# A change to a kernel

A Trainium2 kernel in raw Bass. Each change is traced through the code before it is run; then its result is given, and at the end why.

## The inputs

The reference program's inputs, by name, type and shape:

~~~text
x: float32 [2, 1024, 256]
cond_1024: float32 [2, 256]
L0_cond_weight: float32 [1, 256, 256, 1]
L0_ffn_weight: float32 [256, 256]
L0_ffn_aux_weight1: float32 [256, 256]
L0_ffn_aux_weight2: float32 [256, 256]
L0_ffn_bias: float32 [256]
L1_cond_Wq1: float32 [256, 256]
L1_cond_bq1: float32 [256]
L1_cond_Wq2: float32 [256, 256]
L1_cond_bq2: float32 [256]
L1_cond_Wk1: float32 [256, 256]
L1_cond_bk1: float32 [256]
L1_cond_Wk2: float32 [256, 256]
L1_cond_bk2: float32 [256]
L1_cond_Wv: float32 [512, 256]
L1_cond_bv: float32 [256]
L1_cond_alpha: float32 []
L1_ffn_clip_x: float32 [1]
L1_ffn_clip_down: float32 [1]
L1_ffn_w_gate: float32 [704, 256]
L1_ffn_w_up: float32 [704, 256]
L1_ffn_w_down: float32 [256, 704]
~~~

## The kernel

This version passes the check below. Parts that the changes do not touch are left out, as marked.

~~~python
import math
from contextlib import ExitStack
import concourse.bass as bass
from concourse import mybir
P = 128
B, L, D, I = 2, 1024, 256, 704
DC = D // P
NQ = L // D
TOK = B * L
NT = TOK // P
TPB = L // P
HALF = 512
NH = TOK // HALF
NG = NH
IF = I // P
IREST = I - IF * P
IC = IF + 1
QMAX = 127.0
MAGIC = 1.5 * 2.0 ** 23
MIX_SCALE = 1.0 / math.sqrt(D)
ATT_SCALE = 1.0 / math.sqrt(D)
F32 = mybir.dt.float32
F32R = mybir.dt.float32r
BF16 = mybir.dt.bfloat16
ALU = mybir.AluOpType
ACT = mybir.ActivationFunctionType
X_AXIS = mybir.AxisListType.X
R_MAX = bass.bass_isa.ReduceOp.max
# ... lines 29 to 45 left out
def build_block(nc, x, cond, mix_w, l0_w, l0_a1, l0_a2, l0_bias, wq1, bq1, wq2, bq2, wk1, bk1, wk2, bk2,
# ... lines 47 to 49 left out
    def misc_reads(item):
        return sum(i[0] not in ("query", "value", "rank") for i in misc_order[:misc_at[item] + 1])
    units = [(i, tp * L) for tp in range(B) for i in range(IF)] + [(IF, 0)]
    NU = len(units)
    POOL_UNITS = [1, 3, 5, 7, 9]
    ROWS_FIRST = 4
    WARM0 = 30
    AHEAD = 1
    def units_upto(u, on_pool):
        return sum((v in POOL_UNITS) == on_pool for v in range(u + 1))
    def sums(u):
        return 3 if u == 0 else 2 * (u + 1)
# ... lines 62 to 70 left out
    def upto(piece, stage, engine):
        return sum(q[stage] == engine for q in pieces[:pieces.index(piece) + 1])
    with ExitStack() as ctx:
        def sb(name, shape, dt, scope=ctx):
            return scope.enter_context(nc.sbuf_tensor(name, shape, dt))
        def sem(name):
            return ctx.enter_context(nc.semaphore(name))
        ident = sb("ident", [P, P], F32)
        identb = sb("identb", [P, P], BF16)
        ones = sb("ones", [P, P], F32)
# ... lines 81 to 86 left out
        VW = D + 2
# ... lines 88 to 102 left out
        gus = sb("gus", [P, 12], F32)
        x1T = sb("x1T", [P, NH, DC, HALF], F32)
        with ExitStack() as scope:
            xn = sb("xn", [P, B, DC, NQ * D], F32, scope)
        with ExitStack() as scope:
            yst = sb("yst", [P, NH, DC, HALF], F32, scope)
        prob = sb("prob", [P, 2, L], F32)
        pth = sb("pth", [P, 2, TPB, P], F32R)
# ... lines 111 to 114 left out
        with ExitStack() as scope:
            wl = sb("wl", [P, DC, D], F32, scope)
            wmix = sb("wmix", [P, B, DC, D], F32, scope)
            wf = sb("wf", [P, DC, D], F32, scope)
            a1 = sb("a1", [P, DC, D], F32, scope)
            a2 = sb("a2", [P, DC, D], F32, scope)
            wq2s = sb("wq2s", [P, DC, D], F32, scope)
            wk2s = sb("wk2s", [P, DC, D], F32, scope)
            wq1s = sb("wq1s", [P, DC, D], F32, scope)
            wk1s = sb("wk1s", [P, DC, D], F32, scope)
        a1T, wfT = x1T[:, NH - 1, :, 0:D], x1T[:, NH - 1, :, D:2 * D]
        a12 = a1
        wqT, wkT = wf, wl
        with ExitStack() as scope:
            wgn = sb("wgn", [P, IC, D], F32, scope)
            wun = sb("wun", [P, IC, D], F32, scope)
            wdn = sb("wdn", [P, DC, I], F32, scope)
            w8g = sb("w8g", [P, IC * D], BF16, scope)
        w8 = [w8g] + [wgn[:, k * IC // 2:(k + 1) * IC // 2, :].bitcast(BF16).rearrange("p a b -> p (a b)")
                      for k in range(2)]
        sb("hold_weights", [P, 2 * IC * D + DC * I + IC * D // 2], F32)
        with ExitStack() as scope:
            xh = sb("xh", [P, B, DC, NQ * D], F32R, scope)
            xl = sb("xl", [P, B, DC, NQ * D], F32R, scope)
            x1h = sb("x1h", [P, B, DC, L], F32R, scope)
            x1l = sb("x1l", [P, B, DC, L], F32R, scope)
            vh = sb("vh", [P, NT, D], F32R, scope)
            vl = sb("vl", [P, NT, D], F32R, scope)
            with ExitStack() as inner:
                wTh = sb("wTh", [P, B, DC, D], F32R, inner)
                wTl = sb("wTl", [P, B, DC, D], F32R, inner)
                mh = sb("mh", [P, DC, D], F32R, inner)
                ml = sb("ml", [P, DC, D], F32R, inner)
            with ExitStack() as inner:
                ptl = sb("ptl", [P, 2, TPB, P], F32R, inner)
        with ExitStack() as scope:
            hid = sb("hid", [P, IF, TOK], F32, scope)
            hidr = sb("hidr", [P, L], F32, scope)
            hq = sb("hq", [P, IF, TOK], BF16, scope)
            hqr = sb("hqr", [P, L], BF16, scope)
            xq = sb("xq", [P, DC, TOK], BF16, scope)
            sil = sb("sil", [P, 4, L], F32, scope)
            upc = sb("upc", [P, 2, L], F32, scope)
        ps = ctx.enter_context(nc.psum_tensor("ps", [P, 8, HALF], F32))
        MISC = 7
        own_bank = {("out", NT - 1): 6, ("down", 0): 4, ("down", 1): 5, ("up", 1): 7}
        def attended(j):
            return ps[:, 6, (j % 2) * D:(j % 2 + 1) * D] if j < NT - 1 else ps[:, 3, 0:D]
        def probT_bank(j, a):
            return a + (4 if j < NT - 1 else 0)
        EARLY_V = 12
        cs = {}
        at = 0
        for name, n in (("ss", 4), ("s2", 4), ("rt", 4), ("r0", 4), ("t0", 4), ("dn", 4), ("ucol", 2), ("wbcol", 2),
                        ("q1", 4), ("prod", 4), ("bb", 2), ("bb0", 1), ("za", 2), ("zn", 2), ("ea", 2), ("se", 2),
                        ("re", 2), ("nap", 2), ("coef", 2), ("xs", 8), ("xsum", 4), ("vx", 4), ("vc", 4),
                        ("rcol", 4), ("ew", 2), ("sg", 2), ("sg127", 2), ("mx", 2), ("m2", 2), ("nb", 2), ("ls", 4),
                        ("rl", 2), ("am", 1), ("ama", 1), ("sx", 1), ("ix", 1), ("hm", 1), ("hma", 1), ("hs", 1),
                        ("ih", 1), ("dsc", 2), ("junk", 1)):
            cs[name] = (at, n)
            at += n
        assert at <= 160
        def col(name, i=0, n=1):
            a = cs[name][0] + i
            return small[:, a:a + n]
        def flat(t):
            return t.rearrange("p a b -> p (a b)")
        ld_rows, ld_scal, ld_y, ld_mix = sem("ld_rows"), sem("ld_scal"), sem("ld_y"), sem("ld_mix")
        ld_x = [[sem(f"ld_x{b}{c}") for c in range(DC)] for b in range(B)]
        ld_a1, ld_a2, ld_wf = sem("ld_a1"), sem("ld_a2"), sem("ld_wf")
        ld_qk, ld_v, ld_q1, ld_ffn = sem("ld_qk"), sem("ld_v"), sem("ld_q1"), sem("ld_ffn")
        zeroed, ident_ready, ones_ready = sem("zeroed"), sem("ident_ready"), sem("ones_ready")
        rowsT_ps, cols_ready = sem("rowsT_ps"), sem("cols_ready")
        v_ready, ss_ready, s2_ready, rt_ready, w_ready = (sem("v_ready"), sem("ss_ready"), sem("s2_ready"),
                                                          sem("rt_ready"), sem("w_ready"))
        wT_ps, wTh_ready, wTl_ready = sem("wT_ps"), sem("wTh_ready"), sem("wTl_ready")
        xh_ready, xl_ready, xl1_ready = sem("xh_ready"), sem("xl_ready"), sem("xl1_ready")
        foldT_ps, a1T_ready, wfT_ready, a12_ps, a12_ready = (sem("foldT_ps"), sem("a1T_ready"), sem("wfT_ready"),
                                                            sem("a12_ps"), sem("a12_ready"))
        m_ps, mh_ready, ml_ready = sem("m_ps"), sem("mh_ready"), sem("ml_ready")
        qkT_ps, wqT_ready, wkT_ready, g_ps = sem("qkT_ps"), sem("wqT_ready"), sem("wkT_ready"), sem("g_ps")
        gh_ready, gl_ready = sem("gh_ready"), sem("gl_ready")
        vec_ps, vec_ready, a1dot_ps = sem("vec_ps"), sem("vec_ready"), sem("a1dot_ps")
        za_ready, ea_ready = sem("za_ready"), sem("ea_ready")
        wv_ready = sem("wv_ready")
        ct_ps, cth_ready, ctl_ready = sem("ct_ps"), sem("cth_ready"), sem("ctl_ready")
        xT_ps, h_ps, tanh_ready = sem("xT_ps"), sem("h_ps"), sem("tanh_ready")
        x1T_ready, x1h_ready, x1l_ready = sem("x1T_ready"), sem("x1h_ready"), sem("x1l_ready")
        q0_ps = sem("q0_ps")
        qh_ready, ql_ready = sem("qh_ready"), sem("ql_ready")
        v_ps, vh_ready, vl_ready = sem("v_ps"), sem("vh_ready"), sem("vl_ready")
        vxc_ready, rcol_ready = sem("vxc_ready"), sem("rcol_ready")
        misc_ps, misc_used = sem("misc_ps"), sem("misc_used")
        s_ps, nb_ready, p_ready = sem("s_ps"), sem("nb_ready"), sem("p_ready")
        t_ps, pth_ready, ptl_ready = sem("t_ps"), sem("pth_ready"), sem("ptl_ready")
        o_ps, o_ready = sem("o_ps"), sem("o_ready")
        sige_ready = sem("sige_ready")
        winv_ready, w8_ready = sem("winv_ready"), sem("w8_ready")
        pool_step, dve_step = sem("pool_step"), sem("dve_step")
        am_ready, ama_ready = sem("am_ready"), sem("ama_ready")
        scales_ready, xclip_ready = sem("scales_ready"), sem("xclip_ready")
        x0scaled_ready = sem("x0scaled_ready")
        ix_ready, xscaled_ready = sem("ix_ready"), sem("xscaled_ready")
        xq_ready, xq1_ready = sem("xq_ready"), sem("xq1_ready")
        gate_ps, up_ps, sil_ready, upc_ready = sem("gate_ps"), sem("up_ps"), sem("sil_ready"), sem("upc_ready")
        hid_dve, hid_pool = sem("hid_dve"), sem("hid_pool")
        hm_ready, hma_ready, ih_ready = sem("hm_ready"), sem("hma_ready"), sem("ih_ready")
        last_y_ready = sem("last_y_ready")
        scaled = {e: sem(f"scaled_{e}") for e in ("act", "pool")}
        clipped = {e: sem(f"clipped_{e}") for e in ("act", "pool")}
        hq_ready = {e: sem(f"hq_ready_{e}") for e in ("act", "pool")}
        yT_ps, yT_ready, y_ps, y_ready, stored = (sem("yT_ps"), sem("yT_ready"), sem("y_ps"), sem("y_ready"),
                                                  sem("stored"))
        def blocks(bank):
            return ps[:, bank, :].rearrange("p (c n) -> p c n", c=DC)
        def square(w):
            return w.rearrange("(c p) n -> p c n", p=P)
        def x_rows(b, c):
            return x[b].rearrange("(c p q) f -> c p (q f)", p=P, q=NQ)[c]
        def half(n):
            return slice((n % 2) * HALF, (n % 2 + 1) * HALF)
        def hidden(u):
            i, t = units[u]
            return hid[:, i, t:t + L] if i < IF else hidr[:]
        def piece_of(full, short, piece):
            n, i, count = piece[:3]
            s = slice(n * HALF, (n + 1) * HALF)
            return full[:, i:i + count, s] if i < IF else short[:, s]
        def multiplied(u):
            pool_has_it = u in POOL_UNITS
            return hid_pool if pool_has_it else hid_dve, units_upto(u, pool_has_it) + (not pool_has_it)
        block = ctx.enter_context(nc.Block())
        @block.sync
        def _(sp):
            sp.dma_start(wl[:], mix_w.rearrange("a (c p) n z -> p (a c) (n z)", p=P)).then_inc(ld_mix, 16)
            sp.dma_start(xn[:, 0, 0, :], x_rows(0, 0)).then_inc(ld_x[0][0], 16)
            sp.dma_start(a1[:], square(l0_a1)).then_inc(ld_a1, 16)
            sp.dma_start(wf[:], square(l0_w)).then_inc(ld_wf, 16)
            sp.dma_start(a2[:], square(l0_a2)).then_inc(ld_a2, 16)
            sp.dma_start(wq2s[:], square(wq2)).then_inc(ld_qk, 16)
            sp.dma_start(wk2s[:], square(wk2)).then_inc(ld_qk, 16)
            for c in range(DC):
                sp.dma_start(xn[:, 1, c, :], x_rows(1, c)).then_inc(ld_x[1][c], 16)
            sp.dma_start(wq1s[:], square(wq1)).then_inc(ld_q1, 16)
            sp.dma_start(wk1s[:], square(wk1)).then_inc(ld_q1, 16)
            sp.dma_start(wvf[:], wv.rearrange("(c p) n -> p c n", p=P)).then_inc(ld_v, 16)
            sp.wait_ge(g_ps, 1)
            sp.wait_ge(vec_ps, 1)
            for w, wn in ((w_gate, wgn), (w_up, wun)):
                sp.dma_start(wn[:, 0:IF, :], w[0:IF * P, :].rearrange("(c p) n -> p c n", p=P)).then_inc(ld_ffn, 16)
                for side in range(2):
                    sp.dma_start(wn[side * IREST:(side + 1) * IREST, IF, :], w[IF * P:I, :]).then_inc(ld_ffn, 16)
            sp.dma_start(wdn[:], w_down.rearrange("(c p) n -> p c n", p=P)).then_inc(ld_ffn, 16)
            for n in range(NH):
                b, q0 = n // 2, 2 * (n % 2)
                for oc in range(DC):
                    if n * DC + oc + 1 < NH * DC:
                        sp.wait_ge(y_ready, n * DC + oc + 1)
                    else:
                        sp.wait_ge(last_y_ready, 1)
                    sp.dma_start(out[b].rearrange("(c p q) f -> c p (q f)", p=P, q=NQ)[oc][:, q0 * D:(q0 + 2) * D],
                                 yst[:, n, oc, :]).then_inc(stored, 16)
            sp.wait_ge(stored, 16 * NH * DC)
        @block.scalar
        def _(act):
            act.dma_start(ybc[:], cond.partition_broadcast(P)).then_inc(ld_y, 16)
            act.dma_start(xn[:, 0, 1, :], x_rows(0, 1)).then_inc(ld_x[0][1], 16)
            act.wait_ge(ones_ready, 1)
            act.activation(col("junk"), ones[:, 0:1], ACT.Sqrt)
            def copy(dst, src, ready):
                act.activation(dst, src, ACT.Copy).then_inc(ready, 1)
            def row_norms():
                for k in range(0, B * DC, 2):
                    act.wait_ge(v_ready, k + 1)
                    act.activation(outT[:, 0, k * D:(k + 1) * D], wmix[:, k // DC, k % DC, :], ACT.Square,
                                   accum_out=col("ss", k)).then_inc(ss_ready, 1)
                act.wait_ge(s2_ready, 1)
                act.activation(col("rt", 0, 4), col("s2", 0, 4), ACT.Sqrt).then_inc(rt_ready, 1)
            def x_hi(b, c):
                act.wait_ge(ld_x[b][c], 16)
                copy(xh[:, b, c, :], xn[:, b, c, :], xh_ready)
            def mixT_hi(b):
                act.wait_ge(wT_ps, b + 1)
                copy(wTh[:, b], ps[:, 4 + b, :], wTh_ready)
            def mixed_hi(n):
                for c in range(DC):
                    act.wait_ge(ct_ps, n * DC + c + 1)
                    copy(cth[:, n % 2, c, :], ps[:, c, :], cth_ready)
            def layer0_out(n):
                for c in range(DC):
                    act.wait_ge(h_ps, n * DC + c + 1)
                    act.activation(x1T[:, n, c, :], ps[:, 2 + c, :], ACT.Tanh,
                                   bias=cols[:, C_BIAS + c:C_BIAS + c + 1]).then_inc(tanh_ready, 1)
                for c in range(DC):
                    act.wait_ge(x1T_ready, n * DC + c + 1)
                    copy(x1h[:, n // 2, c, half(n)], x1T[:, n, c, :], x1h_ready)
            row_norms()
            x_hi(0, 0)
            x_hi(0, 1)
            act.wait_ge(foldT_ps, 1)
            copy(a1T, blocks(6), a1T_ready)
            mixT_hi(0)
            mixT_hi(1)
            act.wait_ge(a12_ps, 1)
            copy(a12[:], blocks(2), a12_ready)
            x_hi(1, 0)
            mixed_hi(0)
# ... lines 322 to 324 left out
            act.wait_ge(m_ps, 1)
            copy(mh[:], blocks(3), mh_ready)
            act.wait_ge(qkT_ps, 1)
            copy(wqT[:], blocks(6), wqT_ready)
            layer0_out(0)
            act.wait_ge(g_ps, 1)
            copy(gh[:], ps[:, 6, :], gh_ready)
            mixed_hi(2)
            act.wait_ge(za_ready, 3)
# ... lines 334 to 340 left out
            for c in range(DC):
                copy(wvh[:, c, 0:D], wvf[:, DC + c, :], wv_ready)
            def query_hi(g, c, src):
                act.activation(xh[:, g // 2, c, half(g)], src, ACT.Identity, bias=col("ucol", c)).then_inc(qh_ready, 1)
# ... lines 345 to 349 left out
            def value_hi(v, bank):
                copy(vh[:, v, :], ps[:, bank, 0:D], vh_ready)
            def softmax(j):
                act.wait_ge(nb_ready, j + 1)
                if j >= 2:
                    act.wait_ge(t_ps, 2 * (j - 1))
                if j >= 4:
                    act.wait_ge(o_ready, j - 3)
                act.activation(prob[:, j % 2, :], ps[:, 2 * (j % 2):2 * (j % 2) + 2, :], ACT.Exp,
                               bias=col("nb", j % 2), scale=ATT_SCALE,
                               accum_out=col("ls", j % 4)).then_inc(p_ready, 1)
            def probT_hi(j):
                for a in range(2):
                    act.wait_ge(t_ps, 2 * j + a + 1)
                    if j >= 2:
                        act.wait_ge(o_ps, j - 1)
                    copy(pth[:, j % 2, a * 4:(a + 1) * 4, :], ps[:, probT_bank(j, a), :], pth_ready)
            def out_hi(j):
                act.wait_ge(misc_ps, misc_at[("out", j)] + 1)
                act.wait_ge(rcol_ready, DC)
                for c in range(DC):
                    ins = act.activation(outT[:, c, j * P:(j + 1) * P], ps[:, own_bank.get(("out", j), MISC), c * P:(c + 1) * P], ACT.Identity,
                                         bias=col("rcol", c * B + j // TPB))
                ins.then_inc(misc_used, 1)
# ... lines 374 to 405 left out
            probT_hi(NT - 2)
            probT_hi(NT - 1)
            out_hi(NT - 3)
            act.activation(col("junk"), ones[:, 0:1], ACT.Silu)
            for item in misc_order[misc_at[("out", NT - 2)]:]:
                if item[0] == "out":
                    out_hi(item[1])
                else:
                    extra_read(item)
            def round_off(dst, src, clipped, count, ready):
                act.wait_ge(clipped, count)
                act.activation(dst, src, ACT.Identity, bias=-MAGIC).then_inc(ready, 1)
            def x_round(n):
                for c in range(DC):
                    s = slice(n * HALF, (n + 1) * HALF)
                    round_off(xq[:, c, s], outT[:, c, s], xclip_ready, n * DC + c + 1, xq_ready)
            act.wait_ge(ix_ready, 1)
            t = outT[:, 1, 0:HALF]
            act.activation(t, t, ACT.Identity, scale=col("ix"), bias=MAGIC).then_inc(x0scaled_ready, 1)
            x_round(0)
            x_round(1)
            act.wait_ge(scales_ready, 1)
            def silu(u, s=slice(0, L)):
                act.activation(sil[:, u % 4, s], flat(ps[:, 4 * (u % 2):4 * (u % 2) + 2, :])[:, s], ACT.Silu,
                               scale=gus[:, units[u][0]:units[u][0] + 1]).then_inc(sil_ready, 1)
            def up_copy(u):
                m, up_row = units_upto(u, True) - 1, IC + units[u][0]
                act.wait_ge(up_ps, sums(u))
                if m >= 2:
                    act.wait_ge(hid_pool, m - 1)
                act.activation(upc[:, m % 2, :], flat(ps[:, 4 * (u % 2) + 2:4 * (u % 2) + 4, :]), ACT.Copy,
                               scale=gus[:, up_row:up_row + 1]).then_inc(upc_ready, 1)
            for u in range(NU):
                if u == 0:
                    for a in range(2):
                        act.wait_ge(gate_ps, (1, sums(0))[a])
                        silu(0, slice(a * HALF, (a + 1) * HALF))
                    continue
                act.wait_ge(gate_ps, sums(u))
                if u >= 4:
                    act.wait_ge(*multiplied(u - 4))
                silu(u)
                if u - AHEAD in POOL_UNITS:
                    up_copy(u - AHEAD)
            def rows_out(n, ocs=range(DC)):
                for oc in ocs:
                    act.wait_ge(y_ps, n * DC + oc + 1)
                    copy(yst[:, n, oc, :], ps[:, 4 + 2 * (n % 2) + oc, :], y_ready)
            act.wait_ge(ih_ready, 1)
            for what, n in piece_turns:
                for q in [q for q in pieces if q[0] == n]:
                    t = piece_of(hid, hidr, q)
                    if what == "scale" and q[3] == "act":
                        act.activation(t, t, ACT.Identity, scale=col("ih"), bias=MAGIC).then_inc(scaled["act"], 1)
                    if what == "convert" and q[4] == "act":
                        round_off(piece_of(hq, hqr, q), t, clipped["act"], upto(q, 4, "act"), hq_ready["act"])
            for n in range(NH - 1):
                rows_out(n)
            rows_out(NH - 1, [0])
        @block.vector
        def _(dve):
            steps = [0]
            def link(ins):
                steps[0] += 1
                ins.then_inc(dve_step, 1)
                dve.wait_ge(dve_step, steps[0])
            def low(dst, src, hi, ready):
                dve.tensor_tensor(dst, src, hi.bitcast(F32), ALU.subtract).then_inc(ready, 1)
            dve.memset(ones[:], 1.0).then_inc(ones_ready, 1)
            dve.wait_ge(ld_y, 16)
            dve.wait_ge(ld_mix, 16)
            for k in range(B * DC):
                dve.tensor_tensor(wmix[:, k // DC, k % DC, :], wl[:, k % DC, :], ybc[:, k // DC, :],
                                  ALU.mult).then_inc(v_ready, 1)
            for k in range(1, B * DC, 2):
                dve.wait_ge(v_ready, B * DC)
                w = wmix[:, k // DC, k % DC, :]
                dve.scalar_tensor_tensor(out=outT[:, 0, k * D:(k + 1) * D], in0=w, scalar=1.0, in1=w, op0=ALU.mult,
                                         op1=ALU.mult, accum_out=col("ss", k)).then_inc(ss_ready, 1)
            dve.wait_ge(ss_ready, B * DC)
            dve.tensor_scalar(col("s2", 0, 4), col("ss", 0, 4), MIX_SCALE * MIX_SCALE, 1e-8, ALU.mult,
                              ALU.add).then_inc(s2_ready, 1)
            dve.wait_ge(rt_ready, 1)
            link(dve.reciprocal(col("r0", 0, 4), col("rt", 0, 4)))
            link(dve.tensor_tensor(col("t0", 0, 4), col("r0", 0, 4), col("r0", 0, 4), ALU.mult))
            link(dve.tensor_tensor(col("t0", 0, 4), col("t0", 0, 4), col("s2", 0, 4), ALU.mult))
            link(dve.tensor_scalar(col("t0", 0, 4), col("t0", 0, 4), -0.5 * MIX_SCALE, 1.5 * MIX_SCALE, ALU.mult,
                                   ALU.add))
            link(dve.tensor_tensor(col("dn", 0, 4), col("r0", 0, 4), col("t0", 0, 4), ALU.mult))
            for k in range(B * DC):
                w = wmix[:, k // DC, k % DC, :]
                dve.tensor_scalar(w, w, col("dn", k), None, ALU.mult).then_inc(w_ready, 1)
            dve.wait_ge(xh_ready, 2)
            low(xl[:, 0, 1, :], xn[:, 0, 1, :], xh[:, 0, 1, :], xl_ready)
            for b in range(B):
                dve.wait_ge(wTh_ready, b + 1)
                low(flat(wTl[:, b]), ps[:, 4 + b, :], flat(wTh[:, b]), wTl_ready)
                if b == 0:
                    dve.wait_ge(foldT_ps, 2)
                    dve.tensor_copy(wfT, blocks(7)).then_inc(wfT_ready, 1)
            def mixed_lo(n):
                for c in range(DC):
                    dve.wait_ge(cth_ready, n * DC + c + 1)
                    low(ctl[:, n % 2, c, :], ps[:, c, :], cth[:, n % 2, c, :], ctl_ready)
            def layer0_add(n):
                for c in range(DC):
                    dve.wait_ge(xT_ps, n * DC + c + 1)
                    dve.wait_ge(tanh_ready, n * DC + c + 1)
                    t = x1T[:, n, c, :]
                    dve.scalar_tensor_tensor(out=t, in0=ps[:, 4 + c, :], scalar=1.0, in1=t, op0=ALU.mult,
                                             op1=ALU.add, accum_out=col("xs", n * DC + c)).then_inc(x1T_ready, 1)
# ... lines 517 to 556 left out
            def broadcast_softmax():
                dve.wait_ge(ea_ready, B)
                link(dve.tensor_scalar(col("se", 0, 2), col("ea", 0, 2), float(L), None, ALU.mult))
                link(dve.reciprocal(col("re", 0, 2), col("se", 0, 2)))
                link(dve.tensor_tensor(col("re", 0, 2), col("re", 0, 2), col("ea", 0, 2), ALU.mult))
                dve.wait_ge(ld_scal, 48)
                link(dve.tensor_scalar(col("nap", 0, 2), col("re", 0, 2), scal[:, 0:1], -1.0, ALU.mult, ALU.mult))
                link(dve.tensor_scalar(col("coef", 0, 2), col("nap", 0, 2), float(L), 1.0, ALU.mult, ALU.add))
                dve.wait_ge(sige_ready, 1)
                link(dve.tensor_scalar(col("sg", 0, 2), col("ew", 0, 2), 1.0, None, ALU.add))
                link(dve.reciprocal(col("sg", 0, 2), col("sg", 0, 2)))
                link(dve.tensor_scalar(col("sg127", 0, 2), col("sg", 0, 2), 1.0 / QMAX, None, ALU.mult))
            def rank_one_vectors():
                xs = col("xs", 0, 8).rearrange("p (b h c) -> p b h c", b=B, h=2)
                link(dve.tensor_tensor(col("xsum", 0, 4).rearrange("p (b c) -> p b c", b=B), xs[:, :, 0, :],
                                       xs[:, :, 1, :], ALU.add))
                for b in range(B):
                    into = [col(v, 0, 4).rearrange("p (c b) -> p c b", b=B)[:, :, b] for v in ("vx", "vc")]
                    dve.tensor_scalar(into[0], col("xsum", b * DC, DC), col("nap", b), None,
                                      ALU.mult).then_inc(vxc_ready, 1)
                    dve.tensor_scalar(into[1], cols[:, C_COND + b * DC:C_COND + (b + 1) * DC], col("coef", b), None,
                                      ALU.mult).then_inc(vxc_ready, 1)
            def query_lo(g, c, src):
                dve.wait_ge(qh_ready, g * DC + c + 1)
                dve.scalar_tensor_tensor(out=xl[:, g // 2, c, half(g)], in0=src, scalar=col("ucol", c),
                                         in1=xh[:, g // 2, c, half(g)].bitcast(F32), op0=ALU.add,
                                         op1=ALU.subtract).then_inc(ql_ready, 1)
# ... lines 584 to 588 left out
            def value_lo(v, bank):
                dve.wait_ge(vh_ready, v + 1)
                dve.tensor_scalar(tcol[:, v:v + 1], ps[:, bank, D:D + 1], col("bb0"), None, ALU.add)
                low(vl[:, v, :], ps[:, bank, 0:D], vh[:, v, :], vl_ready)
            def row_max(j):
                dve.wait_ge(s_ps, j + 1)
                if j >= 2:
                    dve.wait_ge(p_ready, j - 1)
                link(dve.tensor_reduce(col("mx", j % 2), flat(ps[:, 2 * (j % 2):2 * (j % 2) + 2, :]), X_AXIS, ALU.max))
                link(dve.tensor_tensor(col("m2", j % 2), col("mx", j % 2), tcol[:, j:j + 1], ALU.add))
                dve.tensor_scalar(col("nb", j % 2), col("m2", j % 2), tcol[:, j:j + 1], -ATT_SCALE, ALU.subtract,
                                  ALU.mult).then_inc(nb_ready, 1)
            def probT_lo(j):
                for a in range(2):
                    dve.wait_ge(pth_ready, 2 * j + a + 1)
                    low(flat(ptl[:, j % 2, a * 4:(a + 1) * 4, :]), ps[:, probT_bank(j, a), :],
                        flat(pth[:, j % 2, a * 4:(a + 1) * 4, :]), ptl_ready)
            def attention_out(j):
                dve.wait_ge(p_ready, j + 1)
                link(dve.reciprocal(col("rl", j % 2), col("ls", j % 4)))
                dve.wait_ge(o_ps, j + 1)
                if j >= 2:
                    dve.wait_ge(misc_ps, misc_at[("out", j - 2)] + 1)
                dve.tensor_scalar(on_s[:, j % 2, :], attended(j), col("rl", j % 2), None,
                                  ALU.mult).then_inc(o_ready, 1)
            def out_max(j):
                dve.wait_ge(misc_used, misc_reads(("out", j)))
                dve.tensor_reduce(amax[:, j:j + 1], outT[:, :, j * P:(j + 1) * P], mybir.AxisListType.XY, ALU.max,
                                  apply_absolute_value=True).then_inc(am_ready, 1)
            def ffn_weight_scales(k, part):
                dve.wait_ge(ld_ffn, 16 * 7)
                wn, at_col, n = ((wgn, 0, IC // 2), (wun, IC, IC // 2), (wdn, 2 * IC, DC // 2))[k]
                s = slice(at_col + part * n, at_col + (part + 1) * n)
                link(dve.tensor_reduce(wmax[:, s], wn[:, part * n:(part + 1) * n, :], X_AXIS, ALU.max,
                                       apply_absolute_value=True))
                link(dve.tensor_scalar(wsc[:, s], wmax[:, s], 1.0 / QMAX, None, ALU.mult))
                dve.reciprocal(winv[:, s], wsc[:, s]).then_inc(winv_ready, 1)
# ... lines 626 to 641 left out
                def extra_lo(item):
                    dve.wait_ge(misc_ps, misc_at[item] + 1)
                    if item[0] == "query":
                        query_lo(item[1], item[2], ps[:, MISC, :])
                    else:
                        value_lo(item[1], MISC)
# ... lines 648 to 673 left out
            def x_quantise(n):
                for c in range(DC):
                    t = outT[:, c, n * HALF:(n + 1) * HALF]
                    if n == 0 and c == 1:
                        dve.wait_ge(x0scaled_ready, 1)
                    elif n < 2:
                        link(dve.tensor_scalar(t, t, col("ix"), MAGIC, ALU.mult, ALU.add))
                    else:
                        dve.wait_ge(xscaled_ready, (n - 2) * DC + c + 1)
                    dve.tensor_scalar(t, t, MAGIC + QMAX, MAGIC - QMAX - 1.0, ALU.min, ALU.max).then_inc(xclip_ready, 1)
            x_quantise(0)
            dve.tensor_scalar(gus[:], wsc[:, 0:12], col("sx"), None, ALU.mult).then_inc(scales_ready, 1)
            for n in range(1, NH):
                x_quantise(n)
            dve.wait_ge(scales_ready, 1)
            def multiply(u, s=slice(0, L)):
                i, k = units[u][0], u % 2
                dve.scalar_tensor_tensor(out=hidden(u)[:, s], in0=flat(ps[:, 4 * k + 2:4 * k + 4, :])[:, s],
                                         scalar=gus[:, IC + i:IC + i + 1], in1=sil[:, u % 4, s], op0=ALU.mult,
                                         op1=ALU.mult).then_inc(hid_dve, 1)
            def hidden_max(u):
                dve.tensor_reduce(hmax[:, u:u + 1], hidden(u), X_AXIS, ALU.max,
                                  apply_absolute_value=True).then_inc(hm_ready, 1)
            due = []
            for u in range(NU):
                if u in POOL_UNITS:
                    due.append(u)
                    continue
                if u == 0:
                    for a in range(2):
                        dve.wait_ge(sil_ready, a + 1)
                        dve.wait_ge(up_ps, (1, sums(0))[a])
                        multiply(0, slice(a * HALF, (a + 1) * HALF))
                else:
                    dve.wait_ge(sil_ready, u + 2)
                    dve.wait_ge(up_ps, sums(u))
                    multiply(u)
                for v in [u] + [v for v in due if v <= u - 1]:
                    dve.wait_ge(*multiplied(v))
                    hidden_max(v)
                due = [v for v in due if v > u - 1]
            for v in due:
                dve.wait_ge(*multiplied(v))
                hidden_max(v)
            dve.wait_ge(hm_ready, NU)
            dve.tensor_reduce(col("hm"), hmax[:], X_AXIS, ALU.max).then_inc(hm_ready, 1)
            dve.wait_ge(hma_ready, 1)
            link(dve.tensor_scalar(col("hs"), col("hma"), col("sg127", 1), None, ALU.mult))
            dve.reciprocal(col("ih"), col("hs")).then_inc(ih_ready, 1)
            dve.wait_ge(ih_ready, 1)
            def down_out(n):
                for c in range(DC):
                    dve.wait_ge(yT_ps, n * DC + c + 1)
                    t = x1T[:, n, c, :]
                    dve.scalar_tensor_tensor(out=t, in0=ps[:, 2 * (n % 2) + c, :], scalar=col("dsc", c), in1=t,
                                             op0=ALU.mult, op1=ALU.add).then_inc(yT_ready, 1)
            for n in range(NH):
                for q in pieces:
                    if q[0] != n:
                        continue
                    t = piece_of(hid, hidr, q)
                    if q[3] == "dve":
                        link(dve.tensor_scalar(t, t, col("ih"), MAGIC, ALU.mult, ALU.add))
                    else:
                        dve.wait_ge(scaled[q[3]], upto(q, 3, q[3]))
                    dve.tensor_scalar(t, t, MAGIC + QMAX, MAGIC - QMAX - 1.0, ALU.min,
                                      ALU.max).then_inc(clipped[q[4]], 1)
                if n == 0:
                    link(dve.tensor_scalar(col("dsc", 0, 2), wsc[:, 12:14], col("hs"), None, ALU.mult))
                if n >= 1:
                    down_out(n - 1)
            down_out(NH - 1)
            dve.wait_ge(y_ps, NH * DC)
            dve.tensor_copy(yst[:, NH - 1, DC - 1, :], ps[:, 4 + 2 * ((NH - 1) % 2) + DC - 1, :]).then_inc(last_y_ready, 1)
        @block.gpsimd
        def _(pool):
            pool.memset(ident[:], 0.0).then_inc(zeroed, 1)
            pool.wait_ge(zeroed, 1)
            pool.affine_select(out=ident[:], in_=ident[:], compare_op=ALU.not_equal, fill=1.0, base=0,
                               pattern=[[-1, P]], channel_multiplier=1).then_inc(ident_ready, 1)
            pool.wait_ge(ident_ready, 1)
            pool.tensor_copy(identb[:], ident[:]).then_inc(ident_ready, 1)
            vectors = [(0, cond.rearrange("b (c p) -> (b c) p", p=P))]
            vectors += [(at_row, v.rearrange("(c p) -> c p", p=P)) for at_row, v in
                        ((C_BIAS, l0_bias), (C_BQ1, bq1), (C_BK1, bk1), (C_BQ2, bq2), (C_BK2, bk2), (C_BV, bv))]
            def x_lo(b, c, ready):
                pool.wait_ge(xh_ready, DC * b + c + 1)
                pool.tensor_tensor(xl[:, b, c, :], xn[:, b, c, :], xh[:, b, c, :].bitcast(F32),
                                   ALU.subtract).then_inc(ready, 1)
            for m, (at_row, v) in enumerate(vectors):
                if m == ROWS_FIRST:
                    x_lo(0, 0, xl1_ready)
                pool.dma_start(rows[at_row:at_row + v.shape[0], :], v).then_inc(ld_rows, 16)
            for n, s in enumerate((alpha, clip_x, clip_down)):
                pool.dma_start(scal[:, n:n + 1],
                               s.rearrange("(a b) -> a b", a=1).broadcast_to([P, 1])).then_inc(ld_scal, 16)
            steps = [0]
            def link(ins):
                steps[0] += 1
                ins.then_inc(pool_step, 1)
                pool.wait_ge(pool_step, steps[0])
            def x1_lo(n):
                for c in range(DC):
                    pool.wait_ge(x1h_ready, n * DC + c + 1)
                    pool.tensor_tensor(x1l[:, n // 2, c, half(n)], x1T[:, n, c, :],
                                       x1h[:, n // 2, c, half(n)].bitcast(F32), ALU.subtract).then_inc(x1l_ready, 1)
            for c in range(DC):
                x_lo(1, c, xl1_ready)
            for n in range(NH):
                x1_lo(n)
            for k, wn in enumerate((wgn, wun, wdn)):
                pool.wait_ge(winv_ready, 2 * (k + 1))
                if k == 1:
                    pool.wait_ge(w8_ready, IC)
                for i in range(IC if k < 2 else DC):
                    j = k * IC + i
                    w = wn[:, i, :]
                    link(pool.tensor_scalar(w, w, winv[:, j:j + 1], MAGIC, ALU.mult, ALU.add))
# ... lines 792 to 798 left out
            pool.wait_ge(ix_ready, 1)
            second = [(c, slice(n * HALF, (n + 1) * HALF)) for n in range(2, NH) for c in range(DC)]
            for c, s in second:
                pool.tensor_scalar(outT[:, c, s], outT[:, c, s], col("ix"), MAGIC, ALU.mult,
# ... lines 803 to 824 left out
        def _(pe):
            def square_T(bank, w):
                for i in range(DC):
                    for o in range(DC):
                        last = pe.transpose(ps[:, bank, i * D + o * P:i * D + (o + 1) * P], w[:, o, i * P:(i + 1) * P],
                                            ident[:])
                return last
            def square_mm(bank, aT, b):
                for m in range(DC):
                    for k in range(DC):
                        last = pe.matmul(ps[:, bank, m * D:(m + 1) * D], aT[:, k, m * P:(m + 1) * P], b[:, k, :],
                                         start=(k == 0), stop=(k == DC - 1))
                return last
            def keep_warm(bank, n):
                for _ in range(n):
                    pe.matmul(ps[:, bank, :], identb[:], gateT[:, 0, 0:HALF], start=True, stop=True)
            def three_passes(dst, operands, before=None):
                passes = [p for ah, al, bh, bl in operands for p in ((ah, bh), (ah, bl), (al, bh))]
                for n, (a, b) in enumerate(passes):
                    if before:
                        before(n)
                    last = pe.matmul(dst, a, b, start=(n == 0), stop=(n == len(passes) - 1))
                return last
            def mix(n):
                b, q0 = n // 2, 2 * (n % 2)
                pe.wait_ge(wTl_ready, b + 1)
                if b == 0:
                    pe.wait_ge(xl_ready, 1)
                pe.wait_ge(xl1_ready, DC * b + 1)
                for c in range(DC):
                    if n >= 1:
                        pe.wait_ge(ctl_ready, (n - 1) * DC + c + 1)
                    for k in range(2):
                        f0 = (q0 + k) * D + c * P
                        last = three_passes(ps[:, c, k * D:(k + 1) * D],
                                            [(xh[:, b, i, f0:f0 + P], xl[:, b, i, f0:f0 + P], wTh[:, b, i, :],
                                              wTl[:, b, i, :]) for i in range(DC)])
                    last.then_inc(ct_ps, 1)
            def x_T(n):
                b, q0 = n // 2, 2 * (n % 2)
                for c in range(DC):
                    if n == 0:
# ... lines 867 to 869 left out
                    for k in range(2):
                        for o in range(DC):
                            f0 = (q0 + k) * D + c * P
                            last = pe.transpose(ps[:, 4 + c, k * D + o * P:k * D + (o + 1) * P],
                                                xn[:, b, o, f0:f0 + P], ident[:])
                    last.then_inc(xT_ps, 1)
            def project(n):
                pe.wait_ge(ctl_ready, DC * (n + 1))
                if n == 0:
                    pe.wait_ge(ml_ready, 1)
                for c in range(DC):
                    if n >= 1:
                        pe.wait_ge(tanh_ready, (n - 1) * DC + c + 1)
                    three_passes(ps[:, 2 + c, :], [(mh[:, k, c * P:(c + 1) * P], ml[:, k, c * P:(c + 1) * P],
                                                    cth[:, n % 2, k, :], ctl[:, n % 2, k, :])
                                                   for k in range(DC)]).then_inc(h_ps, 1)
            pe.wait_ge(ident_ready, 1)
            for _ in range(WARM0):
                pe.transpose(ps[:, 0, 0:P], ident[:], ident[:])
            pe.wait_ge(ld_a1, 16)
            square_T(6, a1).then_inc(foldT_ps, 1)
# ... lines 891 to 903 left out
            pe.wait_ge(ld_rows, 16 * 7)
            pe.transpose(ps[:, 6, 0:16], rows[:], ident[0:16, 0:16]).then_inc(rowsT_ps, 1)
            square_mm(3, wfT, a12).then_inc(m_ps, 1)
            pe.wait_ge(ld_qk, 32)
# ... lines 908 to 937 left out
            def query(g, c, bank):
                b = g // 2
                pe.wait_ge(x1l_ready, DC * (g + 1))
                return three_passes(ps[:, bank, :], [(gh[:, k, c * P:(c + 1) * P], gl[:, k, c * P:(c + 1) * P],
                                                      x1h[:, b, k, half(g)], x1l[:, b, k, half(g)])
                                                     for k in range(DC)])
            pe.wait_ge(ctl_ready, DC * NH)
            pe.wait_ge(gl_ready, 1)
            for c in range(DC):
# ... lines 947 to 949 left out
            def value(v, bank):
                b, t = v // TPB, slice((v % TPB) * P, (v % TPB + 1) * P)
                if v % 4 == 0:
                    pe.wait_ge(x1l_ready, DC * (v // 4 + 1))
                return three_passes(ps[:, bank, 0:VW], [(x1h[:, b, k, t], x1l[:, b, k, t], wvh[:, k, :], wvl[:, k, :])
                                                        for k in range(DC)])
            def scores(j):
# ... lines 957 to 960 left out
                if j < 2:
                    pe.wait_ge(tanh_ready, DC * NH)
                else:
                    pe.wait_ge(p_ready, j - 1)
# ... lines 965 to 970 left out
            def prob_T(j):
                pe.wait_ge(p_ready, j + 1)
                for a in range(2):
                    if j == 0:
                        pe.wait_ge(vl_ready, EARLY_V)
                    elif j < NT - 1:
                        pe.wait_ge(ptl_ready, 2 * j + a - 1)
                    for k in range(4):
                        last = pe.transpose(ps[:, probT_bank(j, a), k * P:(k + 1) * P],
                                            prob[:, j % 2, (4 * a + k) * P:(4 * a + k + 1) * P], ident[:])
                    last.then_inc(t_ps, 1)
            def attend(j):
# ... lines 983 to 988 left out
                def before(n):
                    if n == 12:
                        pe.wait_ge(ptl_ready, 2 * j + 2)
# ... lines 992 to 1007 left out
            def out_T(j):
                if ("out", j) not in own_bank:
                    misc_turn(("out", j))
                pe.wait_ge(o_ready, j + 1)
                for c in range(DC):
                    last = pe.transpose(ps[:, own_bank.get(("out", j), MISC), c * P:(c + 1) * P], on_s[:, j % 2, c * P:(c + 1) * P], ident[:])
                last.then_inc(misc_ps, 1)
            def ffn_weight_T(kind, c):
                k = {"gate": 0, "up": 1, "down": 2}[kind]
                pe.wait_ge(w8_ready, {"gate": IC, "up": 2 * IC, "down": 2 * IC + DC}[kind])
                dst = ps[:, own_bank.get((kind, c), MISC), :].bitcast(BF16)
                for i in range(IC):
                    if k < 2:
                        m = P if i < IF else IREST
                        last = pe.transpose(dst[:, i * P:i * P + m], w8[k][0:m, i * D + c * P:i * D + (c + 1) * P],
                                            identb[0:m, 0:m])
                    elif i < IF:
                        last = pe.transpose(dst[:, i * P:(i + 1) * P], w8[k][:, c * I + i * P:c * I + (i + 1) * P],
                                            identb[:])
                    else:
                        pe.transpose(dst[:, i * P:(i + 1) * P], w8[k][:, (c + 1) * I - P:(c + 1) * I], identb[:])
                        last = pe.transpose(dst[0:IREST, i * P:(i + 1) * P], w8[k][:, (c + 1) * I - IREST:(c + 1) * I],
                                            identb[:])
                return last
            def do_extra(item):
                if own_bank.get(item, MISC) == MISC:
                    misc_turn(item)
                if item[0] == "query":
                    last = query(item[1], item[2], MISC)
                elif item[0] == "value":
                    last = value(item[1], MISC)
                elif item[0] == "rank":
                    last = rank_columns()
                else:
                    last = ffn_weight_T(*item)
                last.then_inc(misc_ps, 1)
            for v in range(EARLY_V):
# ... lines 1045 to 1047 left out
                if v == 2:
                    pe.wait_ge(x1T_ready, DC * NH)
                if v in (4, 8):
                    scores(v // 4 - 1)
# ... lines 1052 to 1054 left out
            def rank_columns():
                pe.wait_ge(vxc_ready, 2 * B)
                for m in range(DC):
                    for k in range(DC):
                        for n, (w, v) in enumerate(((wvf[:, DC + k, :], "vx"), (wvf[:, k, :], "vc"))):
                            last = pe.matmul(ps[:, MISC, 2 * m:2 * m + 2], w[:, m * P:(m + 1) * P], col(v, k * B, B),
                                             start=(k == 0 and n == 0), stop=(k == DC - 1 and n == 1))
                return last
# ... lines 1063 to 1096 left out
            def up_read(u):
                return (upc_ready, units_upto(u, True)) if u in POOL_UNITS else multiplied(u)
# ... lines 1099 to 1105 left out
            def gate(u):
                pe.wait_ge(sil_ready, u)
                for a in range(2):
                    ffn_half(u, 0, a)
            gate(2)
            for u in range(2, NU):
                if u + 1 < NU:
                    gate(u + 1)
                pe.wait_ge(*up_read(u - 2))
                for a in range(2):
                    ffn_half(u, 1, a)
            pe.wait_ge(sil_ready, NU)
            keep_warm(4, 36)
            def down(n):
                b = n // 2
                if n == 0:
                    pe.wait_ge(*up_read(NU - 1))
                def product(i, c):
                    dst = ps[:, 2 * (n % 2) + c, :]
                    if i < IF:
                        return pe.matmul(dst, downT[:, i, c * P:(c + 1) * P], hq[:, i, n * HALF:(n + 1) * HALF],
                                         start=(i == 0), stop=False)
                    side = slice(b * IREST, (b + 1) * IREST)
                    return pe.matmul(dst, downT[side, IF, c * P:(c + 1) * P], hqr[side, half(n)], start=False,
                                     stop=True).then_inc(yT_ps, 1)
                def piece_ready(i):
                    q = [q for q in pieces if q[:2] == (n, i)]
                    if q:
                        pe.wait_ge(hq_ready[q[0][4]], upto(q[0], 4, q[0][4]))
                if n == 0:
                    for i in range(IC):
                        piece_ready(i)
                        for c in range(DC):
                            product(i, c)
                else:
                    for c in range(DC):
                        if n >= 2:
                            pe.wait_ge(yT_ready, (n - 2) * DC + c + 1)
                        for i in range(IC):
                            if c == 0:
                                piece_ready(i)
                            product(i, c)
            def rows_back(n):
                pe.wait_ge(yT_ready, DC * (n + 1))
                for oc in range(DC):
                    if n >= 2:
                        pe.wait_ge(y_ready, (n - 2) * DC + oc + 1)
                    for k in range(2):
                        for c in range(DC):
                            s = k * D + oc * P
                            last = pe.transpose(ps[:, 4 + 2 * (n % 2) + oc, k * D + c * P:k * D + (c + 1) * P],
                                                x1T[:, n, c, s:s + P], ident[:])
                    last.then_inc(y_ps, 1)
            down(0)
            down(1)
            rows_back(0)
            down(2)
            rows_back(1)
            down(3)
            rows_back(2)
            rows_back(3)
INPUTS = ["x", "cond_1024", "L0_cond_weight", "L0_ffn_weight", "L0_ffn_aux_weight1", "L0_ffn_aux_weight2",
          "L0_ffn_bias", "L1_cond_Wq1", "L1_cond_bq1", "L1_cond_Wq2", "L1_cond_bq2", "L1_cond_Wk1", "L1_cond_bk1",
          "L1_cond_Wk2", "L1_cond_bk2", "L1_cond_Wv", "L1_cond_bv", "L1_cond_alpha", "L1_ffn_clip_x",
          "L1_ffn_clip_down", "L1_ffn_w_gate", "L1_ffn_w_up", "L1_ffn_w_down"]
def kernel(**inputs):
    import numpy as np
    import concourse.bacc as bacc
    from concourse.bass_utils import run_bass_kernel_spmd
    nc = bacc.Bacc("TRN2", target_bir_lowering=False, num_devices=1)
    arrays, args = {}, []
    for name in INPUTS:
        a = np.ascontiguousarray(inputs[name])
        if a.ndim == 0:
            a = a.reshape(1)
        arrays[f"in_{name}"] = a
        args.append(nc.dram_tensor(f"in_{name}", a.shape, mybir.dt.from_np(a.dtype), kind="ExternalInput").ap())
    args.append(nc.dram_tensor("result", (B, L, D), F32, kind="ExternalOutput").ap())
    build_block(nc, *args)
    r = run_bass_kernel_spmd(nc, [arrays], core_ids=[0])
    return r.results[0]["result"]
~~~

## The check

Each version is built for the chip and then run in the instruction-level simulator with its race detector on. The run must end, and the outputs must be finite and agree with the reference within bounds. A version can fail by a data race, a semaphore race, a deadlock, NaN or inf, wrong values, a read of memory that it has not written, or a refusal by the build. The simulator fills memory that was never written with NaN and refuses most reads of bytes that still belong to an earlier tile.

## Change 1, to the kernel above

~~~diff
--- before.py
+++ after.py
@@ -156,6 +156,7 @@
             sil = sb("sil", [P, 4, L], F32, scope)
             upc = sb("upc", [P, 2, L], F32, scope)
         ps = ctx.enter_context(nc.psum_tensor("ps", [P, 8, HALF], F32))
+        LAST_Y = 4 + 2 * ((NH - 1) % 2)
         MISC = 7
         own_bank = {("out", NT - 1): 6, ("down", 0): 4, ("down", 1): 5, ("up", 1): 7}
         def attended(j):
@@ -219,7 +220,7 @@
         gate_ps, up_ps, sil_ready, upc_ready = sem("gate_ps"), sem("up_ps"), sem("sil_ready"), sem("upc_ready")
         hid_dve, hid_pool = sem("hid_dve"), sem("hid_pool")
         hm_ready, hma_ready, ih_ready = sem("hm_ready"), sem("hma_ready"), sem("ih_ready")
-        last_y_ready = sem("last_y_ready")
+        last_y_ready = [sem(f"last_y_ready{oc}") for oc in range(DC)]
         scaled = {e: sem(f"scaled_{e}") for e in ("act", "pool")}
         clipped = {e: sem(f"clipped_{e}") for e in ("act", "pool")}
         hq_ready = {e: sem(f"hq_ready_{e}") for e in ("act", "pool")}
@@ -268,13 +269,16 @@
             for n in range(NH):
                 b, q0 = n // 2, 2 * (n % 2)
                 for oc in range(DC):
-                    if n * DC + oc + 1 < NH * DC:
+                    rows_of = out[b].rearrange("(c p q) f -> c p (q f)", p=P, q=NQ)[oc]
+                    if n < NH - 1:
                         sp.wait_ge(y_ready, n * DC + oc + 1)
-                    else:
-                        sp.wait_ge(last_y_ready, 1)
-                    sp.dma_start(out[b].rearrange("(c p q) f -> c p (q f)", p=P, q=NQ)[oc][:, q0 * D:(q0 + 2) * D],
-                                 yst[:, n, oc, :]).then_inc(stored, 16)
-            sp.wait_ge(stored, 16 * NH * DC)
+                        sp.dma_start(rows_of[:, q0 * D:(q0 + 2) * D], yst[:, n, oc, :]).then_inc(stored, 16)
+                        continue
+                    for k in range(2):
+                        sp.wait_ge(last_y_ready[oc], k + 1)
+                        sp.dma_start(rows_of[:, (q0 + k) * D:(q0 + k + 1) * D],
+                                     yst[:, n, oc, k * D:(k + 1) * D]).then_inc(stored, 16)
+            sp.wait_ge(stored, 16 * ((NH - 1) * DC + 2 * DC))
         @block.scalar
         def _(act):
             act.dma_start(ybc[:], cond.partition_broadcast(P)).then_inc(ld_y, 16)
@@ -447,8 +451,8 @@
                 silu(u)
                 if u - AHEAD in POOL_UNITS:
                     up_copy(u - AHEAD)
-            def rows_out(n, ocs=range(DC)):
-                for oc in ocs:
+            def rows_out(n):
+                for oc in range(DC):
                     act.wait_ge(y_ps, n * DC + oc + 1)
                     copy(yst[:, n, oc, :], ps[:, 4 + 2 * (n % 2) + oc, :], y_ready)
             act.wait_ge(ih_ready, 1)
@@ -461,7 +465,9 @@
                         round_off(piece_of(hq, hqr, q), t, clipped["act"], upto(q, 4, "act"), hq_ready["act"])
             for n in range(NH - 1):
                 rows_out(n)
-            rows_out(NH - 1, [0])
+            for k in range(2):
+                act.wait_ge(y_ps, (NH - 1) * DC + k + 1)
+                copy(yst[:, NH - 1, 0, k * D:(k + 1) * D], ps[:, LAST_Y, k * D:(k + 1) * D], last_y_ready[0])
         @block.vector
         def _(dve):
             steps = [0]
@@ -743,8 +749,10 @@
                 if n >= 1:
                     down_out(n - 1)
             down_out(NH - 1)
-            dve.wait_ge(y_ps, NH * DC)
-            dve.tensor_copy(yst[:, NH - 1, DC - 1, :], ps[:, 4 + 2 * ((NH - 1) % 2) + DC - 1, :]).then_inc(last_y_ready, 1)
+            for k in range(2):
+                dve.wait_ge(y_ps, (NH - 1) * DC + 2 + k + 1)
+                dve.tensor_copy(yst[:, NH - 1, 1, k * D:(k + 1) * D],
+                                ps[:, LAST_Y + 1, k * D:(k + 1) * D]).then_inc(last_y_ready[1], 1)
         @block.gpsimd
         def _(pool):
             pool.memset(ident[:], 0.0).then_inc(zeroed, 1)
@@ -1155,7 +1163,10 @@
                             s = k * D + oc * P
                             last = pe.transpose(ps[:, 4 + 2 * (n % 2) + oc, k * D + c * P:k * D + (c + 1) * P],
                                                 x1T[:, n, c, s:s + P], ident[:])
-                    last.then_inc(y_ps, 1)
+                        if n == NH - 1:
+                            last.then_inc(y_ps, 1)
+                    if n < NH - 1:
+                        last.then_inc(y_ps, 1)
             down(0)
             down(1)
             rows_back(0)
~~~

### Trace

1. Hunks in order.
   - PSUM: adds the constant `LAST_Y = 4 + 2 * ((NH - 1) % 2)`.
   - Semaphores: `last_y_ready` becomes a list of DC semaphores.
   - SP: the last row group is stored as four half-row DMAs, each waiting on `last_y_ready[oc]`. The final `stored` total changes.
   - ACT `rows_out`: the `ocs` argument goes.
   - ACT tail: two half copies from bank LAST_Y into `yst[:, NH-1, 0, ...]`.
   - DVE tail: two half copies from bank LAST_Y + 1 into `yst[:, NH-1, 1, ...]`.
   - PE `rows_back`: for n = NH-1, `y_ps` is incremented after each k instead of after each oc.

2. Constants. TOK = 2048, HALF = 512, so NH = 4, and DC = 2. LAST_Y = 4 + 2*(3 % 2) = 6. `rows_back(3)` writes `ps[:, 4 + 2 * (n % 2) + oc, ...]`, which is bank 6 for oc 0 and bank 7 for oc 1. The readers name LAST_Y and LAST_Y + 1, so the banks agree. Each half k covers columns k*256 to k*256+256. The transposes for that k fill k*256 + c*128 for c = 0, 1, which is exactly this range. No unwritten column is read.

3. Do the `y_ps` counts agree? `rows_back(0)`, `(1)` and `(2)` take the `if n < NH - 1` branch, two increments each, giving 2, 4 and 6. `rows_back(3)` increments after (oc 0, k 0) to 7, (0,1) to 8, (1,0) to 9 and (1,1) to 10. ACT waits for (NH-1)*DC + k + 1 = 7 and 8. DVE waits for 6 + 2 + k + 1 = 9 and 10. In `rows_out(n)` for n 0..2 the waits are 1..6. Only PE increments `y_ps`, and the transposes complete in program order, so every threshold means the intended half. The counts close.

4. Does `y_ready` still serve its waiters? ACT increments it in `rows_out(0..2)`, six times. PE in `rows_back(2)` waits for 1 and 2; in `rows_back(3)` it waits for (3-2)*2 + oc + 1 = 3 and 4. SP waits for up to 2*2 + 1 + 1 = 6. The seventh increment of the old version, from `rows_out(NH - 1, [0])`, was needed by SP's old `y_ready` wait for n = 3, oc = 0. That wait is gone, since n = 3 no longer enters the `n < NH - 1` branch. Nothing waits for 7.

5. Could different increments meet one `last_y_ready` wait? `last_y_ready[0]` is raised only by the two ACT copies, and `last_y_ready[1]` only by the two DVE copies. Each engine's queue is strict FIFO and each increment sits on its own copy. SP waits 1 then 2 on each. The split into two semaphores is what keeps ACT and DVE increments apart; this closes with `last_y_ready = [sem(f"last_y_ready{oc}") ...]`.

6. SP's stores. Six DMAs for n = 0..2, then four: 10 in all. The final wait is 16*(3*2 + 4) = 160, the full total, so no partial count of overlapping DMAs is relied upon. The destination for n = 3 has b = 1 and q0 = 2: columns (2+k)*256 to (3+k)*256 of `rows_of`, 256 wide, against `yst[:, 3, oc, k*256:(k+1)*256]`. The halves together cover the old [512, 1024) range. Shapes match, and the DRAM ranges are disjoint.

7. Is there a cycle at the tail? PE needs `yT_ready` up to 8 from `down_out(3)`, which DVE issues before its new waits. It also needs `y_ready` up to 4, from ACT's `rows_out(1)`, issued before ACT's new waits. At the tail SP waits only on ACT, DVE and its own stores. No engine waits on something behind its own block, so no deadlock.

8. Operand legality. The ACT Copy and DVE `tensor_copy` read fp32 PSUM and write fp32 SBUF at offsets of 0 or 1024 bytes. One PSUM input on DVE is allowed. The build has nothing new to refuse.

9. Now the overlap inside one bank: what orders PE's k = 1 write against ACT's k = 0 read? On PE, for n = 3 and oc = 0, the sequence is:
   - `pe.wait_ge(y_ready, 3)`;
   - two transposes into `ps[:, 6, 0:256]`, the second carrying `last.then_inc(y_ps, 1)` to reach 7;
   - two transposes into `ps[:, 6, 256:512]`, reaching 8.

   Between the increment to 7 and the next transpose there is no wait. On ACT, `act.wait_ge(y_ps, 7)` is followed by the copy of `ps[:, LAST_Y, 0:256]`, also bank 6, all 128 partitions. Once 7 is reached, ACT's read and PE's write proceed with nothing ordering them.

10. Do disjoint columns excuse this? The Trainium skill's PSUM page states that a TensorE write and a ScalarE or VectorE access to the same bank and the same 32-partition quadrant collide even at disjoint columns. It says to guard PSUM by bank and quadrant, not by address. Both accesses here span partitions 0..127, so all four quadrants coincide. The bytes are ordered by the semaphore, but the bank is not.

11. Bank 7 repeats it. At `y_ps` = 9 DVE copies `ps[:, LAST_Y + 1, 0:256]` while PE's (oc 1, k 1) transposes into columns 256:512 have no wait before them. In the old code the increment stood after both k, so ACT's copy of bank 6 began when PE had moved to bank 7, and DVE's copy began after PE's final transpose. That separation is what the change removes.

12. Could timing happen to separate them? The copy starts upon the very increment that precedes the remaining transposes, and PE is free to continue. ACT might lag, busy in `rows_out(2)`, but no line compels that. The access pair is unordered on any schedule. The k = 1 readers are safe: ACT's read after 8 follows the last write of bank 6, and DVE's after 10 the last of bank 7.

13. Weighing. Counts, semaphores, DMA ranges and completion totals all hold, and values would be right if the bank were not shared. The single fault is PE writing the upper half of bank 6, then of bank 7, while ACT or DVE reads the lower half unordered. The check counts a PSUM bank conflict as a data race. The forecast is a data race first met on bank 6; the residual doubt is whether the detector judges by bank or by bytes.

Verdict before the run: it fails with a data race (chance of passing: 24 in 100).

### Result

The version failed with a data race.

~~~text
PsumBankConflict: PSUM bank conflict (core 0): Activation READ(ps) and the earlier PE WRITE(ps) both use PSUM bank 6, partitions 0-31, and nothing orders them: the earlier instruction is PE instruction #1412 and engine Activation is only synchronized with PE instructions through #1410.
Prior Instruction I-3190 :  PE Matmult out=[dt.float32@ps_set+3456:[[4096, 128], [1, 128]]] in=[dt.float32@ident_set:[[128, 128], [1, 128]], dt.float32@x1T_set+3840:[[4096, 128], [1, 128]]] start_tensor_calc=True stop_tensor_calc=True is_transpose=True tile_size=(128, 128) tile_position=(0, 0)  update:S[y_ps]++1
Current Instruction I-559 : ACT Activation wait:S[y_ps]>=7 out=[dt.float32@yst_set+3072:[[4096, 128], [1, 256]]] in=[dt.float32@ps_set+3072:[[4096, 128], [1, 256]], 0, 1, 0] func=ActivationFunctionType.Copy  update:S[last_y_ready0]++1
~~~

## Trying a fix

Steps 9 to 11 found it. The ACT copy waiting for `y_ps` 7 is covered through PE #1410; #1412 writes `ps_set+3456`, bank 6, column 384. Each half needs its own bank: `yT_ready` 8 already frees banks 0 and 1, which also mends bank 7.

~~~diff
--- before.py
+++ after.py
@@ -157,5 +157,5 @@
             upc = sb("upc", [P, 2, L], F32, scope)
         ps = ctx.enter_context(nc.psum_tensor("ps", [P, 8, HALF], F32))
-        LAST_Y = 4 + 2 * ((NH - 1) % 2)
+        LAST_Y = (4 + 2 * ((NH - 1) % 2), 0)
         MISC = 7
         own_bank = {("out", NT - 1): 6, ("down", 0): 4, ("down", 1): 5, ("up", 1): 7}
@@ -468,5 +468,5 @@
             for k in range(2):
                 act.wait_ge(y_ps, (NH - 1) * DC + k + 1)
-                copy(yst[:, NH - 1, 0, k * D:(k + 1) * D], ps[:, LAST_Y, k * D:(k + 1) * D], last_y_ready[0])
+                copy(yst[:, NH - 1, 0, k * D:(k + 1) * D], ps[:, LAST_Y[k], k * D:(k + 1) * D], last_y_ready[0])
         @block.vector
         def _(dve):
@@ -753,5 +753,5 @@
                 dve.wait_ge(y_ps, (NH - 1) * DC + 2 + k + 1)
                 dve.tensor_copy(yst[:, NH - 1, 1, k * D:(k + 1) * D],
-                                ps[:, LAST_Y + 1, k * D:(k + 1) * D]).then_inc(last_y_ready[1], 1)
+                                ps[:, LAST_Y[k] + 1, k * D:(k + 1) * D]).then_inc(last_y_ready[1], 1)
         @block.gpsimd
         def _(pool):
@@ -1162,5 +1162,6 @@
                         for c in range(DC):
                             s = k * D + oc * P
-                            last = pe.transpose(ps[:, 4 + 2 * (n % 2) + oc, k * D + c * P:k * D + (c + 1) * P],
+                            bank = (LAST_Y[k] if n == NH - 1 else 4 + 2 * (n % 2)) + oc
+                            last = pe.transpose(ps[:, bank, k * D + c * P:k * D + (c + 1) * P],
                                                 x1T[:, n, c, s:s + P], ident[:])
                         if n == NH - 1:
~~~

The four last halves now lie in banks 6, 0, 7 and 1, so no reader shares a bank with a later PE write. The wait for `yT_ready` 8 follows `down_out(2)`, the last reader of banks 0 and 1; the `y_ready` waits still guard banks 6 and 7. Counts and columns stay as they were. The new risk is a wrong bank in one of three places, but writers and readers take the same `LAST_Y[k]`. It should pass. Chance of passing: 94 in 100.

The patched version passed the check.

The run confirms the patched version in the simulator; it was not run on a chip. The patch cures the fault: for each `oc` the k = 1 half lies in another bank than the k = 0 half, so no PE write to the reader's bank follows the increment that lets the reader start. No wait was added, so the overlap that change 1 sought between copying one half and transposing the next stays. It gives up only banks 0 and 1 at the tail, idle by then. The try's "Each half needs its own bank" is too strict: a wait on PE for the copy of the k = 0 half, before the k = 1 transposes, would also order the pair, but would give up that overlap.

## Why change 1 failed

The rule that decides the case: two engines that access one PSUM bank in the same 32-partition quadrant must be ordered, even at disjoint columns. The check enforces it, as the message shows, and the Trainium skill's PSUM page states it. Before the change, the one increment per `oc` stood after both k, so a reader began only once PE had left its bank.

That page says overlapping accesses raise `PSUM_COLLISION` and that colliding reads mostly return wrong data, so a chip is exposed too. Whether these two would overlap in time there was not run.

The trace in hindsight. The forecast before the run was right, and for the reported cause. Steps 9 and 10 decided it. The message settles step 13's doubt about "whether the detector judges by bank or by bytes": disjoint columns were refused.

Step 11's second conflict, on bank 7 between DVE and PE, is not named by the message, which reports the one on bank 6. The patched version lacks it, since k = 1 of oc 1 goes to bank 1. The deciding steps did not rest on left-out lines.

To carry over. When a semaphore increment moves from a whole PSUM bank to parts of it so that a reader can start sooner, check whether any later TensorE write that nothing orders after the read falls in the same bank and quadrant. Disjoint columns do not order or separate the two engines.
